# A change to a kernel

A Trainium2 kernel in raw Bass. Each change is traced through the code before it is run; then its result is given, and at the end why.

## The inputs

The reference program's inputs, by name, type and shape:

~~~text
L0_attn_hidden_states: float32 [1, 1024, 512]
L0_attn_Wq_a: float32 [512, 192]
L0_attn_q_a_ln_w: float32 [192]
L0_attn_Wq_b: float32 [192, 6144]
L0_attn_Wkv_a: float32 [512, 128]
L0_attn_kv_a_ln_w: float32 [64]
L0_attn_Wkv_b: float32 [64, 8192]
L0_attn_Wo: float32 [4096, 512]
L0_ffn_gate_w: float32 [1792, 512]
L0_ffn_gate_su: float32 [1792, 4]
L0_ffn_gate_sv: float32 [4, 512]
L0_ffn_up_w: float32 [1792, 512]
L0_ffn_up_su: float32 [1792, 4]
L0_ffn_up_sv: float32 [4, 512]
L0_ffn_down_w: float32 [512, 1792]
L0_ffn_down_su: float32 [512, 4]
L0_ffn_down_sv: float32 [4, 1792]
L1_attn_attn_qkvw: float32 [512, 1536]
L1_attn_attn_qkvb: float32 [1536]
L1_attn_attn_ow: float32 [512, 512]
L1_attn_attn_ob: float32 [512]
L1_ffn_qweight: int32 [512, 512]
L1_ffn_scales: float32 [8192, 1]
L1_ffn_zeros: float32 [8192, 1]
L1_ffn_bias: float32 [512]
~~~

## The kernel

This version passes the check below. Parts that the changes do not touch are left out, as marked.

~~~python
import concourse.bass as bass
from concourse import mybir
from contextlib import ExitStack
F32 = mybir.dt.float32
F32R = mybir.dt.float32r
BF16 = mybir.dt.bfloat16
I32 = mybir.dt.int32
ALU = mybir.AluOpType
ACT = mybir.ActivationFunctionType
AX = mybir.AxisListType
P = 128
S = 1024
D = 512
NT = S // P
ND = D // P
BANK = 512
NHALF = S // BANK
LN_EPS = 1e-5
H = 32
QR, CR = 192, 64
NOPE, ROPE, VD = 128, 64, 128
PAIRS = H // 2
RMS_EPS = 1e-6
MLA_SCALE = float((NOPE + ROPE) ** -0.5)
PACK = 2 * (2 * P + CR + CR + D)
INNER = 1792
NI = INNER // P
# ... lines 28 to 30 left out
HD = 16
# ... lines 32 to 34 left out
def wait(engine, semaphore, value):
    if isinstance(value, int) and value <= 0:
        return
    engine.wait_ge(semaphore, value)
def norm_block(nc, name, x, hT, ident, project=None, out_dram=None, x_dram=None, scalar_work=None, vector_work=None,
               projected=None, hT_dram=None):
    with ExitStack() as ctx:
        sem = lambda n: ctx.enter_context(nc.semaphore(f"{name}_{n}"))
        sb = lambda n, s, d=F32: ctx.enter_context(nc.sbuf_tensor(f"{name}_{n}", s, d))
        var_ready, std_ready, dve_done = sem("var_ready"), sem("std_ready"), sem("dve_done")
# ... lines 45 to 47 left out
            h_ready, ht_ready, ht_used = sem("h_ready"), sem("ht_ready"), sem("ht_used")
# ... lines 49 to 55 left out
        py = [ctx.enter_context(nc.psum_tensor(f"{name}_py{i}", [P, D], F32)) for i in range(2)]
        pt = [ctx.enter_context(nc.psum_tensor(f"{name}_pt{i}", [P, ND, P], F32)) for i in range(2)]
        stats, mv = sb("stats", [P, 2, 6]), sb("mv", [P, 2, 2])
        std, rstd = sb("std", [P, 2]), sb("rstd", [P, 2])
        eps = sb("eps", [P, 1])
        yn, hn = sb("yn", [P, D]), sb("hn", [P, 2, D])
        block = ctx.enter_context(nc.Block())
        norms = (project is not None) + (hT is not None)
# ... lines 64 to 66 left out
            def _(sp):
                for n, (first, end) in enumerate(x_tiles):
                    sp.dma_start(x[:, first:end, :], x_dram[first * P:end * P, :].rearrange("(t p) d -> p t d", p=P)
                                 ).then_inc(x_in[n], 16)
# ... lines 71 to 87 left out
        def _(act):
# ... lines 89 to 92 left out
            for t in range(NT):
                while n < min(norms * (t + 1) + ahead, norms * NT):
                    act.wait_ge(var_ready, n + 1)
                    nc.scalar.activation(std[:, n % 2:n % 2 + 1], mv[:, n % 2, 1:2], ACT.Sqrt,
                                         bias=eps[:, 0:1]).then_inc(std_ready, 1)
# ... lines 98 to 105 left out
        def _(dve):
            done = [0]
            def then(instruction):
                done[0] += 1
                instruction.then_inc(dve_done, 1)
                dve.wait_ge(dve_done, done[0])
            def moments(n, src):
                then(nc.vector.bn_stats(stats[:, n % 2, :], src))
                nc.vector.bn_aggr(mv[:, n % 2, :], stats[:, n % 2, :]).then_inc(var_ready, 1)
            def reciprocal(n):
                dve.wait_ge(std_ready, n + 1)
                then(nc.vector.reciprocal(rstd[:, n % 2:n % 2 + 1], std[:, n % 2:n % 2 + 1]))
# ... lines 118 to 138 left out
            def put_h(t):
                if hT is not None:
                    n = norms * (t + 1) - 1
                    reciprocal(n)
                    wait(dve, ht_ready, t - 1)
                    nc.vector.tensor_scalar(hn[:, t % 2, :], x[:, t, :], mv[:, n % 2, 0:1], rstd[:, n % 2:n % 2 + 1],
                                            ALU.subtract, ALU.mult).then_inc(h_ready, 1)
            def lower(t):
                dve.wait_ge(hT_hi_ready, t + 1)
                tokens = slice(t * P, (t + 1) * P)
                nc.vector.tensor_tensor(hT[1][:, :, tokens], pt[t % 2][:], hT[0][:, :, tokens].bitcast(F32), ALU.subtract
                                        ).then_inc(ht_used, 1)
# ... lines 151 to 172 left out
        if out_dram is not None:
            def store_hT(sp, t):
                sp.wait_ge(ht_used, t + 1)
                tokens = slice(t * P, (t + 1) * P)
                sp.dma_start(hT_dram[:, :, tokens], hT[:, :, tokens]).then_inc(x_out, 16)
            @block.sync
            def _(sp):
                for t in range(NT):
                    sp.wait_ge(x_ready, t + 1)
                    sp.dma_start(out_dram[t * P:(t + 1) * P, :], x[:, t, :]).then_inc(x_out, 16)
                    if hT_dram is not None and t:
                        store_hT(sp, t - 1)
# ... lines 185 to 315 stand in the diff
            def then(instruction):
# ... lines 317 to 377 stand in the diff
        sb = lambda n, s, d=F32: ctx.enter_context(nc.sbuf_tensor(f"mh_{n}", s, d))
        w = sb("w", [P, PACK])
        w_q = w[:, 0:4 * P].rearrange("p (e r) -> p e r", e=2)
        w_k = w[:, 4 * P:4 * P + 2 * CR].rearrange("p (e c) -> p e c", e=2)
# ... lines 382 to 392 left out
        mask, ident_bf = sb("mask", [P, P], BF16), sb("ident_bf", [P, P], BF16)
# ... lines 394 to 401 left out
        hi_ready, lo_ready = sem("hi_ready"), sem("lo_ready")
# ... lines 403 to 405 left out
        block = ctx.enter_context(nc.Block())
# ... lines 407 to 420 left out
        before = lambda i, e: (i, 0) if e == 1 else None if isinstance(i, int) and i == 0 else (i - 1, 1)
# ... lines 422 to 424 left out
        def _(sp):
# ... lines 426 to 428 left out
            def load_rotary(i, e):
                wait(sp, lo_ready, 2 * i + e - 1)
                rows = split_rows(e)[1]
# ... lines 432 to 478 left out
                    nc.tensor.matmul(out, q_hi[e][:, q], m["kt_hi"][e][:, k], start=True, stop=False)
                    nc.tensor.matmul(out, q_hi[e][:, q], m["kt_lo"][e][:, k], start=False, stop=False)
                    last = nc.tensor.matmul(out, q_lo[e][:, q], m["kt_hi"][e][:, k], start=False, stop=not diagonal)
# ... lines 482 to 485 left out
            def turn(i, e, t):
                wait(pe, probs_ready, NT * head(i, e) + t + 1)
                for g in turns_of(t):
                    wait(pe, turn_lo_ready, NTURN * head(i, e) + g - 1)
                    for n, j in enumerate(TURNS[g][1]):
                        last = nc.tensor.transpose(turn_ps[g % 2][:, n, :], probs[:, t % 2, j * P:(j + 1) * P], ident[:])
                    last.then_inc(turns_ready, 1)
# ... lines 493 to 498 left out
                        last = nc.tensor.matmul(mix_ps[:, q0:2 * P], m["values"][:, j, :], part[:, pair % 2, j, q0:2 * P],
                                                start=j == 0 and part is turned_hi,
                                                stop=j == 2 * pair + 1 and part is turned_lo)
# ... lines 502 to 553 left out
            def upper(i, e):
                wait(act, scores_ready, NT * (head(i, e) - 1))
                if e == 0:
                    wait(act, prep_used, 4 * i + 4)
                wait(act, pe_in[e], 16 * (i + 1))
                nc.scalar.copy(q_hi[e][:], q32[e][:]).then_inc(hi_ready, 1)
# ... lines 560 to 616 left out
            nc.vector.tensor_copy(mask[:], m["mask"][:]).then_inc(consts, 1)
            nc.vector.tensor_copy(ident_bf[:], ident[:]).then_inc(consts, 1)
            def lower(i, e):
                wait(dve, hi_ready, head(i, e) + 1)
                nc.vector.tensor_tensor(q_lo[e][:], q32[e][:], q_hi[e][:].bitcast(F32), ALU.subtract).then_inc(lo_ready, 1)
# ... lines 622 to 682 left out
        sem = lambda n: ctx.enter_context(nc.semaphore(f"mo_{n}"))
        sb = lambda n, s, d=F32: ctx.enter_context(nc.sbuf_tensor(f"mo_{n}", s, d))
# ... lines 685 to 700 left out
            def _(sp):
                sp.dma_start(spread_f[:], io["spread_mla"]).then_inc(spread_in, 16)
# ... lines 703 to 726 left out
            def lower(engine, ops, n):
                quarter = slice(n * QUARTER, (n + 1) * QUARTER)
                engine.wait_ge(w_hi_ready, n + 1)
                ops.tensor_tensor(w_lo[:, quarter, :], w_out[:, quarter, :], w_hi[:, quarter, :].bitcast(F32), ALU.subtract)
            @block.gpsimd
            def _(pool):
                lower(pool, nc.gpsimd, 0)
                lower(pool, nc.gpsimd, 1)
# ... lines 735 to 747 left out
        hT = w_out[:, NT:2 * NT, :].rearrange("p a n -> p (a n)").rearrange("p (k s) -> p k s", k=ND)
# ... lines 749 to 757 left out
        def project(pe, t, out):
            pe.wait_ge(a_lo_ready, t + 1)
            products = [(a, w, i) for i in range(PAIRS) for a, w in ((a_hi, w_hi), (a_hi, w_lo), (a_lo, w_hi))]
            for n, (a, w, i) in enumerate(products):
                last = nc.tensor.matmul(out[:], a[:, t % 2, i, :], w[:, i, :], start=n == 0, stop=n == len(products) - 1)
            return last
# ... lines 764 to 770 left out
        sem = lambda s: ctx.enter_context(nc.semaphore(f"ff_{s}"))
        sb = lambda n, s, dt=F32: ctx.enter_context(nc.sbuf_tensor(f"ff_{n}", s, dt))
# ... lines 773 to 778 left out
        hT = d[:, NI - ND:NI, :]
# ... lines 780 to 790 left out
        sv_ready, scale_ready, scaled, hi_ready, split = (sem(s) for s in ("sv_ready", "scale_ready", "scaled", "hi_ready", "split"))
        gate_ready, up_ready, gated_ready, d_ready = sem("gate_ready"), sem("up_ready"), sem("gated_ready"), sem("d_ready")
        block = ctx.enter_context(nc.Block())
        half_of = lambda h: slice(h * BANK, (h + 1) * BANK)
        last = NI // 2 - 1
# ... lines 796 to 804 left out
        def _(pool):
            nc.gpsimd.memset(sides_f[:, RIGHT:SIDES], 0.0).then_inc(cleared, 1)
# ... lines 807 to 810 left out
            def load(it, a):
                wait(sp, split, it - 1)
                sp.dma_start(w[:, a, :], io["w_inner"][bass.ds(it * P, P), :]).then_inc(w_in[a], 16)
# ... lines 814 to 859 left out
            def upper(it, a):
                wait(act, scaled, it + 1)
                wait(act, up_ready, 2 * it - 2)
                nc.scalar.copy(w_hi[:, a, :], w[:, a, 0:2 * D])
                nc.scalar.copy(down_hi[:, bass.ds(it, 1), :].rearrange("p a n -> p (a n)"), w[:, a, 2 * D:3 * D]
                               ).then_inc(hi_ready, 1)
# ... lines 866 to 926 left out
        sem = lambda s: ctx.enter_context(nc.semaphore(f"ai_{s}"))
        sb = lambda n, s, dt=F32: ctx.enter_context(nc.sbuf_tensor(f"ai_{n}", s, dt))
        w = [spare[:, 2 * c:2 * c + 2, :].rearrange("p a n -> p (a n)").rearrange("p (k n) -> p k n", k=ND) for c in range(3)]
        values = [spare[:, 6 + i, :].rearrange("p (h r) -> p h r", h=H) for i in range(2)]
        full = spare[:, 8:10, :].rearrange("p a n -> p (a n)").rearrange("p (a n) -> p a n", n=BANK)
        bias_qk, bias_v = sb("bias_qk", [P, 2 * ND]), sb("bias_v", [P, D])
        ps = [ctx.enter_context(nc.psum_tensor(f"ai_ps{i}", [P, BANK], F32)) for i in range(4)]
        w_in, bias_in = [sem(f"w_in{c}") for c in range(3)], sem("bias_in")
        w_hi_ready, w_ready, ready, full_ready, hi_ready, lo_ready = (sem(s) for s in (
            "w_hi_ready", "w_ready", "ready", "full_ready", "hi_ready", "lo_ready"))
        part_out, v_ready, v_out = [sem(f"part_out{i}") for i in range(3)], sem("v_ready"), [sem(f"v_out{i}") for i in range(2)]
        block = ctx.enter_context(nc.Block())
        NQK = 2 * ND * NHALF
        of = lambda part, c: part[:, ND * c:ND * (c + 1), :]
# ... lines 941 to 981 left out
            def upper(c):
                act.wait_ge(w_in[c], 16)
                nc.scalar.copy(of(w_hi, c), w[c]).then_inc(w_hi_ready, 1)
# ... lines 985 to 996 left out
            def lower(c):
                dve.wait_ge(w_hi_ready, c + 1)
                nc.vector.tensor_tensor(of(w_lo, c), w[c], of(w_hi, c).bitcast(F32), ALU.subtract).then_inc(w_ready, 1)
# ... lines 1000 to 1019 left out
def mha_heads(nc, io, ident, scratch, later):
    with ExitStack() as ctx:
        sem = lambda s: ctx.enter_context(nc.semaphore(f"ah_{s}"))
        sb = lambda n, s, dt=F32: ctx.enter_context(nc.sbuf_tensor(f"ah_{n}", s, dt))
# ... lines 1024 to 1028 left out
        raw, codes = sb("raw", [P, ND, D]), sb("codes", [P, ND, D], I32)
# ... lines 1030 to 1039 left out
        later_in, pool_done = sem("later_in"), sem("pool_done")
        stacks_in = [sem(f"stacks_in{i}") for i in range(2)]
        v_in = [sem(f"v_in{i}") for i in range(2)]
        max_ready, max_taken, row_max_ready, turned, minus_ready, max_row_in = (sem(s) for s in (
            "max_ready", "max_taken", "row_max_ready", "turned", "minus_ready", "max_row_in"))
        scores_ready, probs_ready, mixed, out_taken = (sem(s) for s in ("scores_ready", "probs_ready", "mixed", "out_taken"))
        block = ctx.enter_context(nc.Block())
        NUNIT = NHALF * NT
        MAX_FROM, MAX_BESIDE = 3, (1, 2, 3)
# ... lines 1049 to 1057 left out
        before = lambda r, a: (r, 0) if a == 1 else None if isinstance(r, int) and r == 0 else (r - 1, 1)
# ... lines 1059 to 1109 left out
            def then(instruction):
                n[0] += 1
                instruction.then_inc(pool_done, 1)
                pool.wait_ge(pool_done, n[0])
# ... lines 1114 to 1117 left out
            then(nc.gpsimd.tensor_copy(later["bias"][0][:], bias_f[:]))
            nc.gpsimd.tensor_tensor(later["bias"][1][:], bias_f[:], later["bias"][0][:].bitcast(F32), ALU.subtract)
            then(nc.gpsimd.tensor_copy(later["w_out"][0][:], raw[:]))
            then(nc.gpsimd.tensor_tensor(later["w_out"][1][:], raw[:], later["w_out"][0][:].bitcast(F32), ALU.subtract))
# ... lines 1122 to 1232 left out
        def _(dve):
# ... lines 1234 to 1240 left out
            def join_max(r, a):
# ... lines 1242 to 1244 left out
                flat = half_max[:].rearrange("p h t two -> p (h t) two")
# ... lines 1246 to 1256 left out
def mha_ratios(nc, io, scratch, c_hi, c_lo):
    with ExitStack() as ctx:
        sem = lambda s: ctx.enter_context(nc.semaphore(f"ar_{s}"))
        sb = lambda n, s, dt=F32: ctx.enter_context(nc.sbuf_tensor(f"ar_{n}", s, dt))
# ... lines 1261 to 1264 left out
        ps = [ctx.enter_context(nc.psum_tensor(f"ar_ps{i}", [P, BANK], F32)) for i in range(4)]
        loads, c_in = sem("loads"), sem("c_in")
        ready, spreads, c_ready, c_hi_ready = (sem(s) for s in ("ready", "spreads", "c_ready", "c_hi_ready"))
        block = ctx.enter_context(nc.Block())
        pieces = [(k, slice(half * BANK, (half + 1) * BANK)) for k in range(ND) for half in range(NHALF)]
        @block.sync
        def _(sp):
            sp.dma_start(sums[:], scratch["ctx"][:, HD, :]).then_inc(loads, 16)
            sp.dma_start(select_f[:], io["select_mha"]).then_inc(loads, 16)
            heads = P // HD
            for k in range(ND):
                for h in range(heads):
                    sp.dma_start(c[h * HD:(h + 1) * HD, k, :], scratch["ctx"][heads * k + h, 0:HD, :]).then_inc(c_in, 16)
        @block.tensor
        def _(pe):
            pe.wait_ge(ready, 4)
            for n, (k, cols) in enumerate(pieces):
                wait(pe, c_ready, n - 3)
                nc.tensor.matmul(ps[n % 4][:], select[:, k, :], rows_hi[:, cols], start=True, stop=False)
                nc.tensor.matmul(ps[n % 4][:], select[:, k, :], rows_lo[:, cols], start=False, stop=True).then_inc(spreads, 1)
        @block.scalar
        def _(act):
            act.wait_ge(loads, 32)
            nc.scalar.copy(select[:], select_f[:]).then_inc(ready, 1)
            act.wait_ge(ready, 2)
            nc.scalar.copy(rows_hi[:], inverse[:]).then_inc(ready, 1)
            for n, (k, cols) in enumerate(pieces):
                act.wait_ge(c_ready, n + 1)
                nc.scalar.copy(c_hi[:, k, cols], c[:, k, cols]).then_inc(c_hi_ready, 1)
        @block.vector
        def _(dve):
            dve.wait_ge(loads, 32)
            nc.vector.reciprocal(inverse[:], sums[:]).then_inc(ready, 1)
            dve.wait_ge(ready, 3)
            nc.vector.tensor_tensor(rows_lo[:], inverse[:], rows_hi[:].bitcast(F32), ALU.subtract).then_inc(ready, 1)
            dve.wait_ge(c_in, 16 * H)
            def lower(n):
                k, cols = pieces[n]
                dve.wait_ge(c_hi_ready, n + 1)
                nc.vector.tensor_tensor(c_lo[:, k, cols], c[:, k, cols], c_hi[:, k, cols].bitcast(F32), ALU.subtract)
            for n, (k, cols) in enumerate(pieces):
                dve.wait_ge(spreads, n + 1)
                nc.vector.tensor_tensor(c[:, k, cols], c[:, k, cols], ps[n % 4][:], ALU.mult).then_inc(c_ready, 1)
# ... lines 1308 to 1324 stand in the diff
        ident = sb("ident", [P, P])
        x_dram_out = nc.dram_tensor("x_scratch", (S, D), F32, kind="Internal").ap()
        hT_dram = nc.dram_tensor("hT_scratch", (P, ND, S), F32, kind="Internal").ap()
        scratch = {"qk": nc.dram_tensor("qk_scratch", (2, 2 * D, S), F32, kind="Internal").ap(),
# ... lines 1329 to 1336 stand in the diff
            w_out = sb("w_out", [P, PAIRS, D])
            sums = sb("sums", [P, H, NT])
            with ExitStack() as part:
                sb = lambda n, s, dt=F32: part.enter_context(nc.sbuf_tensor(n, s, dt))
                m = {"peT": peT, "w_out": w_out, "sums": sums,
                     "q1_hi": sb("q1_hi", [P, S], F32R), "q1_lo": sb("q1_lo", [P, S], F32R), "q2": sb("q2", [P, S], F32R),
                     "kt_hi": [sb(f"kt_hi{e}", [P, S], F32R) for e in range(2)],
# ... lines 1344 to 1353 stand in the diff
                return
        x = ctx.enter_context(nc.sbuf_tensor("x", [P, NT, D], F32))
        with ExitStack() as layer:
            sb = lambda n, s, dt=F32: layer.enter_context(nc.sbuf_tensor(n, s, dt))
# ... lines 1358 to 1362 left out
            d_hi_ready, d_lo_ready, used = (layer.enter_context(nc.semaphore(f"fp_{n}")) for n in ("d_hi", "d_lo", "used"))
            def scalar_work(act, t):
                wait(act, used, t - 1)
                nc.scalar.copy(d_hi[:, t % 2, :, :], d[:, :, t * P:(t + 1) * P]).then_inc(d_hi_ready, 1)
            def vector_work(dve, t):
                dve.wait_ge(d_hi_ready, t + 1)
                nc.vector.tensor_tensor(d_lo[:, t % 2, :, :], d[:, :, t * P:(t + 1) * P],
                                        d_hi[:, t % 2, :, :].bitcast(F32), ALU.subtract).then_inc(d_lo_ready, 1)
            def project(pe, t, out):
                pe.wait_ge(d_lo_ready, t + 1)
                products = [(a, w, i) for i in range(NI) for a, w in ((d_hi, down_hi), (d_hi, down_lo), (d_lo, down_hi))]
                for n, (a, w, i) in enumerate(products):
                    last = nc.tensor.matmul(out[:], a[:, t % 2, i, :], w[:, i, :], start=n == 0, stop=n == len(products) - 1)
                return last
# ... lines 1377 to 1383 left out
        with ExitStack() as layer:
# ... lines 1385 to 1387 left out
                     "bias": parts("bias", [1, 2, D]), "ones": sb("ones", [1, P], F32R)}
# ... lines 1389 to 1391 left out
            def linear(source, weights, bias):
                def project(pe, t, out):
# ... lines 1394 to 1407 left out
def layouts(i):
# ... lines 1409 to 1411 left out
    wq = a["L0_attn_Wq_b"].reshape(QR, H, NOPE + ROPE)
# ... lines 1413 to 1418 left out
                                   wkv[:, :, NOPE:].transpose(1, 2, 0), wo)]
    qw, kw = a["L0_attn_q_a_ln_w"], a["L0_attn_kv_a_ln_w"]
    one = np.ones((CR,), np.float32)
    w_a = np.concatenate([a["L0_attn_Wq_a"], a["L0_attn_Wkv_a"]], 1)
# ... lines 1423 to 1429 stand in the diff
    mask = np.where(below, np.float32(-1e30), np.float32(0))
    rows = np.arange(P)
    spread_mla = np.zeros((H, PAIRS, P), np.float32)
    for n in range(PAIRS):
# ... lines 1434 to 1436 left out
        select_mha[k * (P // HD) + rows // HD, k, rows] = 1
    qkv_b = a["L1_attn_attn_qkvb"]
    return {
        "x": c(a["L0_attn_hidden_states"].reshape(S, D)), "ident": np.eye(P, dtype=np.float32),
# ... lines 1441 to 1447 stand in the diff
                                     a["L0_ffn_down_w"].T.reshape(NI, P, D)], 2).reshape(NI * P, 3 * D)),
        "sides": c(np.concatenate([a["L0_ffn_gate_su"].T, a["L0_ffn_up_su"].T, a["L0_ffn_down_su"].T,
                                   a["L0_ffn_gate_sv"], a["L0_ffn_up_sv"], a["L0_ffn_down_sv"]], 1)),
# ... lines 1451 to 1457 left out
def kernel(**inputs):
# ... lines 1459 to 1463 left out
    io = {k[3:]: nc.dram_tensor(k, v.shape, mybir.dt.from_np(v.dtype), kind="ExternalInput").ap() for k, v in arrays.items()}
# ... lines 1465 to 1468 left out
~~~

## The check

Each version is built for the chip and then run in the instruction-level simulator with its race detector on. The run must end, and the outputs must be finite and agree with the reference within bounds. A version can fail by a data race, a semaphore race, a deadlock, NaN or inf, wrong values, a read of memory that it has not written, or a refusal by the build. The simulator fills memory that was never written with NaN and refuses most reads of bytes that still belong to an earlier tile.

## Change 1, to the kernel above

~~~diff
--- before.py
+++ after.py
@@ -185,131 +185,193 @@
                 if hT_dram is not None:
                     store_hT(sp, NT - 1)
                 sp.wait_ge(x_out, 16 * NT * (1 if hT_dram is None else 2))
-def mla_inputs(nc, io, hT, ident, m):
+def front(nc, io, ident, m, rows_scratch):
     with ExitStack() as ctx:
-        sem = lambda n: ctx.enter_context(nc.semaphore(f"mi_{n}"))
-        sb = lambda n, s, d=F32: ctx.enter_context(nc.sbuf_tensor(f"mi_{n}", s, d))
+        sem = lambda n: ctx.enter_context(nc.semaphore(f"fr_{n}"))
+        sb = lambda n, s, d=F32: ctx.enter_context(nc.sbuf_tensor(f"fr_{n}", s, d))
+        NCH = H * ROPE // BANK
+        HPC = BANK // ROPE
+        NROT = NT * NCH
+        BATCH = 2
+        NB = NT // BATCH
+        HN = 4
+        flat = lambda ap: ap.rearrange("p a n -> p (a n)")
+        w_pe = flat(m["peT"][:, 0:4, :]).rearrange("p (a n) -> p a n", a=2)
+        x = flat(m["peT"][:, 4:8, :]).rearrange("p (t d) -> p t d", d=D)
+        hT = flat(m["w_out"][:, 0:ND * S // D, :]).rearrange("p (k s) -> p k s", k=ND)
+        spare = flat(m["w_out"][:, ND * S // D:2 * ND * S // D, :])
+        raw = spare[:, 0:NT * (QR + CR + ROPE)].rearrange("p (t n) -> p t n", t=NT)
+        qn = spare[:, NT * (QR + CR + ROPE):].rearrange("p (t n) -> p t n", t=NT)
         w_a = sb("w_a", [P, ND, QR + CR + ROPE])
-        w_pe = m["peT"][:, 0:4, :].rearrange("p a n -> p (a n)").rearrange("p (a n) -> p a n", a=2)
         w_pe_hi, w_pe_lo = sb("w_pe_hi", [P, 2, H * ROPE], F32R), sb("w_pe_lo", [P, 2, H * ROPE], F32R)
         cos, sin = sb("cos", [P, NT, ROPE]), sb("sin", [P, NT, ROPE])
-        squares = sb("squares", [P, QR])
-        ssq, std, rstd = sb("ssq", [P, 2, 2]), sb("std", [P, 2, 2]), sb("rstd", [P, 2, 2])
-        eps = sb("eps", [P, 1])
-        qn = sb("qn", [P, 2, QR])
-        ck = sb("ck", [P, 2, 3 * CR])
-        rope_k = sb("rope_k", [P, 2, ROPE])
+        hn = sb("hn", [P, HN, D])
+        stats, mv = sb("stats", [P, NT, 6]), sb("mv", [P, NT, 2])
+        ln_std, ln_rstd, ln_eps = sb("ln_std", [P, NT]), sb("ln_rstd", [P, NT]), sb("ln_eps", [P, 1])
+        squares = sb("squares", [P, 2, QR + CR])
+        ssq, std, rstd = sb("ssq", [P, 2, NT]), sb("std", [P, 2, NT]), sb("rstd", [P, 2, NT])
+        q_eps, k_eps = sb("q_eps", [P, 1]), sb("k_eps", [P, 1])
+        ck = sb("ck", [P, NT, 3 * CR])
+        rope_k = sb("rope_k", [P, NT, 2, ROPE])
         rope_a, rope_b = sb("rope_a", [P, 2, BANK]), sb("rope_b", [P, 2, BANK])
         q_pe = sb("q_pe", [P, 4, BANK])
-        full = m["w_out"][:, ND * S // D:2 * ND * S // D, :].rearrange("p a n -> p (a n)").rearrange("p (a n) -> p a n", n=S)
-        kt32, qn32 = full[:, 0:2, :], full[:, 2:4, :]
-        down = [ctx.enter_context(nc.psum_tensor(f"mi_down{i}", [P, BANK], F32)) for i in range(2)]
-        turned = [ctx.enter_context(nc.psum_tensor(f"mi_turned{i}", [P, 4, P], F32)) for i in range(2)]
-        pq = [ctx.enter_context(nc.psum_tensor(f"mi_pq{i}", [P, BANK], F32)) for i in range(2)]
-        loads = sem("loads")
-        down_ready = sem("down_ready")
-        ssq_ready, std_ready = sem("ssq_ready"), sem("std_ready")
-        tok_ready, turned_ready, turned_used = sem("tok_ready"), sem("turned_ready"), sem("turned_used")
-        dve_done, parts_hi, parts_ready = sem("dve_done"), sem("parts_hi"), sem("parts_ready")
-        w_hi_ready, w_ready = sem("w_hi_ready"), sem("w_ready")
-        eps_set = w_ready
-        pq_ready, pq_used = sem("pq_ready"), sem("pq_used")
+        ps = [ctx.enter_context(nc.psum_tensor(f"fr_ps{i}", [P, BANK], F32)) for i in range(8)]
+        pt = [ps[i][:].rearrange("p (k n) -> p k n", k=ND) for i in range(2)]
+        down, turn = ps[2:4], ps[4:6]
+        pq, turned = ps[0:4], [ps[i][:].rearrange("p (k n) -> p k n", k=4) for i in range(6, 8)]
+        x_in = [sem(f"x_in{n}") for n in range(1 + NT // 2)]
+        ident_in, w_a_in, tables_in, scales_in, w_pe_in, rest_in = (sem(s) for s in (
+            "ident_in", "w_a_in", "tables_in", "scales_in", "w_pe_in", "rest_in"))
+        var_ready, ln_std_ready, h_ready, ht_ready, ht_used = (sem(s) for s in (
+            "var_ready", "ln_std_ready", "h_ready", "ht_ready", "ht_used"))
+        eps_set, dve_done, pool_done = sem("eps_set"), sem("dve_done"), sem("pool_done")
+        down_ready, ssq_ready, down_used, std_ready = sem("down_ready"), sem("ssq_ready"), sem("down_used"), sem("std_ready")
+        tok_ready, turn_ready, hi_ready, parts_ready = sem("tok_ready"), sem("turn_ready"), sem("hi_ready"), sem("parts_ready")
+        w_ready, pq_ready, pq_used = sem("w_ready"), sem("pq_ready"), sem("pq_used")
         pe_ready, pt_ready, pt_used = sem("pe_ready"), sem("pt_ready"), sem("pt_used")
         block = ctx.enter_context(nc.Block())
-        n_loads = 11
-        NCH = H * ROPE // BANK
-        HPC = BANK // ROPE
+        tile_of = lambda t: slice(t * P, (t + 1) * P)
+        tokens_of = lambda b: slice(b * BATCH * P, (b + 1) * BATCH * P)
         @block.sync
         def _(sp):
-            for dst, src in ((w_a[:], io["w_a"]), (cos[:], io["cos"]), (sin[:], io["sin"]),
-                             (m["qw1"][:], io["qw1"]), (m["qw2"][:], io["qw2"]),
-                             (w_pe[:, 0, :], io["w_pe"][0:P, :]), (w_pe[0:QR - P, 1, :], io["w_pe"][P:QR, :]),
-                             (w_pe[QR - P:P, 1, :], io["w_pe"][P:QR, :]),
-                             (m["kw"][:], io["kw"]), (m["kw2"][:], io["kw2"]), (m["mask"][:], io["mask"])):
-                sp.dma_start(dst, src).then_inc(loads, 16)
+            rows = io["x"].rearrange("(t p) d -> p t d", p=P)
+            sp.dma_start(x[:, 0:1, :], rows[:, 0:1, :]).then_inc(x_in[0], 16)
+            sp.dma_start(ident[:], io["ident"]).then_inc(ident_in, 16)
+            sp.dma_start(x[:, 1:2, :], rows[:, 1:2, :]).then_inc(x_in[1], 16)
+            sp.dma_start(w_a[:], io["w_a"]).then_inc(w_a_in, 16)
+            for t in range(2, NT, 2):
+                sp.dma_start(x[:, t:t + 2, :], rows[:, t:t + 2, :]).then_inc(x_in[1 + t // 2], 16)
+            for dst, src in ((cos[:], io["cos"]), (sin[:], io["sin"])):
+                sp.dma_start(dst, src).then_inc(tables_in, 16)
+            for dst, src in ((m["qw1"][:], io["qw1"]), (m["qw2"][:], io["qw2"]), (m["kw"][:], io["kw"])):
+                sp.dma_start(dst, src).then_inc(scales_in, 16)
+            for dst, src in ((w_pe[:, 0, :], io["w_pe"][0:P, :]), (w_pe[0:QR - P, 1, :], io["w_pe"][P:QR, :]),
+                             (w_pe[QR - P:P, 1, :], io["w_pe"][P:QR, :])):
+                sp.dma_start(dst, src).then_inc(w_pe_in, 16)
+            for dst, src in ((m["kw2"][:], io["kw2"]), (m["mask"][:], io["mask"]), (rows_scratch, io["rows_01"])):
+                sp.dma_start(dst, src).then_inc(rest_in, 16)
+            sp.wait_ge(rest_in, 48)
         @block.tensor
         def _(pe):
-            pe.wait_ge(loads, 16 * n_loads)
+            def turn_h(t):
+                pe.wait_ge(h_ready, t + 1)
+                wait(pe, ht_used, t - 1)
+                for k in range(ND):
+                    last = nc.tensor.transpose(pt[t % 2][:, k, :], hn[:, t % HN, k * P:(k + 1) * P], ident[:])
+                last.then_inc(ht_ready, 1)
             def project(t):
-                wait(pe, tok_ready, t - 1)
+                pe.wait_ge(ht_used, t + 1)
+                wait(pe, down_used, t - 1)
                 for k in range(ND):
-                    last = nc.tensor.matmul(down[t % 2][:, 0:QR + CR + ROPE], hT[:, k, t * P:(t + 1) * P],
+                    last = nc.tensor.matmul(down[t % 2][:, 0:QR + CR + ROPE], hT[:, k, tile_of(t)],
                                             w_a[:, k, :], start=k == 0, stop=k == ND - 1)
                 last.then_inc(down_ready, 1)
-            def turn(t):
-                pe.wait_ge(tok_ready, t + 1)
-                wait(pe, turned_used, t - 1)
-                nc.tensor.transpose(turned[t % 2][:, 0, :], qn[:, t % 2, 0:P], ident[:])
-                nc.tensor.transpose(turned[t % 2][0:QR - P, 1, :], qn[:, t % 2, P:QR], ident[:])
-                nc.tensor.transpose(turned[t % 2][:, 2, :], ck[:, t % 2, 0:P], ident[:])
-                nc.tensor.transpose(turned[t % 2][:, 3, :], ck[:, t % 2, CR:CR + P], ident[:]).then_inc(turned_ready, 1)
-            project(0)
-            for t in range(NT):
-                if t + 1 < NT:
-                    project(t + 1)
-                turn(t)
+            def turn_parts(b):
+                pe.wait_ge(tok_ready, b + 1)
+                wait(pe, parts_ready, b)
+                for n in range(BATCH):
+                    t = b * BATCH + n
+                    of = lambda kind: slice((2 * (kind % 2) + n) * P, (2 * (kind % 2) + n + 1) * P)
+                    nc.tensor.transpose(turn[0][:, of(0)], qn[:, t, 0:P], ident[:])
+                    nc.tensor.transpose(turn[0][0:QR - P, of(1)], qn[:, t, P:QR], ident[:])
+                    nc.tensor.transpose(turn[1][:, of(2)], ck[:, t, 0:P], ident[:])
+                    last = nc.tensor.transpose(turn[1][:, of(3)], ck[:, t, CR:CR + P], ident[:])
+                last.then_inc(turn_ready, 1)
             def rotary(n):
                 t, c = divmod(n, NCH)
-                wait(pe, pq_used, n - 1)
-                tokens, cols = slice(t * P, (t + 1) * P), slice(c * BANK, (c + 1) * BANK)
+                if n == 0:
+                    pe.wait_ge(w_ready, 1)
+                    pe.wait_ge(down_used, NT)
+                    pe.wait_ge(ht_used, NT)
+                if c == 0:
+                    pe.wait_ge(parts_ready, t // BATCH + 1)
+                wait(pe, pq_used, n - 3)
+                tokens, cols = tile_of(t), slice(c * BANK, (c + 1) * BANK)
                 for k, (q, weights) in enumerate((
                         (m["q1_hi"][:, tokens], w_pe_hi[:, 0, cols]), (m["q1_hi"][:, tokens], w_pe_lo[:, 0, cols]),
                         (m["q1_lo"][:, tokens], w_pe_hi[:, 0, cols]), (m["q2"][:, tokens], w_pe_hi[:, 1, cols]),
-                        (m["q2"][0:QR - P, tokens], w_pe_lo[0:QR - P, 1, cols]))):
-                    last = nc.tensor.matmul(pq[n % 2][:], q, weights, start=k == 0, stop=k == 4)
+                        (m["q2"][:, tokens], w_pe_lo[:, 1, cols]))):
+                    last = nc.tensor.matmul(pq[n % 4][:], q, weights, start=k == 0, stop=k == 4)
                 last.then_inc(pq_ready, 1)
             def turn_pe(n):
-                t, c = divmod(n, NCH)
                 pe.wait_ge(pe_ready, n + 1)
                 wait(pe, pt_used, n - 1)
                 for a in range(4):
                     last = nc.tensor.transpose(turned[n % 2][:, a, :], q_pe[:, n % 4, a * P:(a + 1) * P], ident[:])
                 last.then_inc(pt_ready, 1)
-            pe.wait_ge(w_ready, 2)
-            pe.wait_ge(parts_ready, NT)
-            for n in range(NT * NCH):
+            pe.wait_ge(ident_in, 16)
+            turn_h(0)
+            pe.wait_ge(w_a_in, 16)
+            for t in range(NT):
+                if t + 1 < NT:
+                    turn_h(t + 1)
+                project(t)
+                if t % 2 and t >= 3:
+                    turn_parts((t - 3) // 2)
+            for n in range(NROT):
                 rotary(n)
-                if n >= 2:
-                    turn_pe(n - 2)
-            turn_pe(NT * NCH - 2)
-            turn_pe(NT * NCH - 1)
+                if n == 2:
+                    turn_parts(NB - 1)
+                if n >= 3:
+                    turn_pe(n - 3)
+            for n in range(NROT - 3, NROT):
+                turn_pe(n)
         @block.scalar
         def _(act):
-            act.wait_ge(loads, 16 * n_loads)
-            act.wait_ge(eps_set, 1)
-            def norms(t):
+            def ln_root(t):
+                act.wait_ge(var_ready, t + 1)
+                nc.scalar.activation(ln_std[:, t:t + 1], mv[:, t, 1:2], ACT.Sqrt, bias=ln_eps[:, 0:1]).then_inc(ln_std_ready, 1)
+            def take_h(t):
+                act.wait_ge(ht_ready, t + 1)
+                nc.scalar.copy(hT[:, :, tile_of(t)], pt[t % 2]).then_inc(ht_used, 1)
+            def take_down(t):
                 act.wait_ge(down_ready, t + 1)
-                nc.scalar.activation(squares[:], down[t % 2][:, 0:QR], ACT.Square,
-                                     accum_out=ssq[:, t % 2, 0:1]).then_inc(ssq_ready, 1)
-                act.wait_ge(ssq_ready, 2 * t + 1)
-                nc.scalar.activation(squares[:, 0:CR], down[t % 2][:, QR:QR + CR], ACT.Square,
-                                     accum_out=ssq[:, t % 2, 1:2]).then_inc(ssq_ready, 1)
-                act.wait_ge(ssq_ready, 2 * t + 2)
-                nc.scalar.activation(std[:, t % 2, 0:1], ssq[:, t % 2, 0:1], ACT.Sqrt, scale=1.0 / QR,
-                                     bias=eps[:, 0:1])
-                nc.scalar.activation(std[:, t % 2, 1:2], ssq[:, t % 2, 1:2], ACT.Sqrt, scale=1.0 / CR,
-                                     bias=eps[:, 0:1]).then_inc(std_ready, 1)
-            nc.scalar.copy(w_pe_hi[:], w_pe).then_inc(w_hi_ready, 1)
-            norms(0)
-            for t in range(NT):
-                if t + 1 < NT:
-                    norms(t + 1)
-                act.wait_ge(turned_ready, t + 1)
-                tt = slice(t * P, (t + 1) * P)
-                nc.scalar.mul(qn32[:, 0, tt], turned[t % 2][:, 0, :], m["qw1"][:, 0:1])
-                nc.scalar.mul(qn32[0:QR - P, 1, tt], turned[t % 2][0:QR - P, 1, :], m["qw2"][:, 0:1])
-                nc.scalar.mul(kt32[:, 0, tt], turned[t % 2][:, 2, :], m["kw"][:, 0:1])
-                nc.scalar.mul(kt32[:, 1, tt], turned[t % 2][:, 3, :], m["kw"][:, 1:2]).then_inc(turned_used, 1)
-                act.wait_ge(turned_used, t + 1)
-                nc.scalar.copy(m["q1_hi"][:, tt], qn32[:, 0, tt])
-                nc.scalar.copy(m["q2"][0:QR - P, tt], qn32[0:QR - P, 1, tt])
+                wait(act, ssq_ready, 2 * (t - 1))
+                nc.scalar.activation(squares[:, t % 2, 0:QR], down[t % 2][:, 0:QR], ACT.Square,
+                                     accum_out=ssq[:, 0, t:t + 1]).then_inc(ssq_ready, 1)
+                nc.scalar.activation(squares[:, t % 2, QR:QR + CR], down[t % 2][:, QR:QR + CR], ACT.Square,
+                                     accum_out=ssq[:, 1, t:t + 1]).then_inc(ssq_ready, 1)
+                nc.scalar.copy(raw[:, t, :], down[t % 2][:, 0:QR + CR + ROPE]).then_inc(down_used, 1)
+            def roots(b):
+                now = slice(b * BATCH, (b + 1) * BATCH)
+                act.wait_ge(ssq_ready, 2 * BATCH * (b + 1))
+                nc.scalar.activation(std[:, 0, now], ssq[:, 0, now], ACT.Sqrt, scale=1.0 / (QR * MLA_SCALE ** 2),
+                                     bias=q_eps[:, 0:1])
+                nc.scalar.activation(std[:, 1, now], ssq[:, 1, now], ACT.Sqrt, scale=1.0 / CR, bias=k_eps[:, 0:1]
+                                     ).then_inc(std_ready, 1)
+            def upper(b):
+                tt = tokens_of(b)
+                act.wait_ge(turn_ready, b + 1)
+                if b == 0:
+                    act.wait_ge(scales_in, 48)
+                nc.scalar.mul(m["q1_hi"][:, tt], turn[0][:, 0:2 * P], m["qw1"][:, 0:1])
+                nc.scalar.mul(m["q2"][0:QR - P, tt], turn[0][0:QR - P, 2 * P:4 * P], m["qw2"][:, 0:1])
                 for e in range(2):
-                    last = nc.scalar.copy(m["kt_hi"][e][:, tt], kt32[:, e, tt])
-                last.then_inc(parts_hi, 1)
-            for n in range(NT * NCH):
+                    last = nc.scalar.mul(m["kt_hi"][e][:, tt], turn[1][:, 2 * e * P:2 * (e + 1) * P], m["kw"][:, e:e + 1])
+                last.then_inc(hi_ready, 1)
+            def take_pe(n):
                 t, c = divmod(n, NCH)
                 act.wait_ge(pt_ready, n + 1)
-                nc.scalar.copy(m["peT"][:, 4 * c:4 * c + 4, t * P:(t + 1) * P], turned[n % 2][:]).then_inc(pt_used, 1)
+                nc.scalar.copy(m["peT"][:, 4 * c:4 * c + 4, tile_of(t)], turned[n % 2]).then_inc(pt_used, 1)
+            act.wait_ge(eps_set, 1)
+            for t in range(HN - 1):
+                ln_root(t)
+            for t in range(NT):
+                take_h(t)
+                if t + HN - 1 < NT:
+                    ln_root(t + HN - 1)
+                if t:
+                    take_down(t - 1)
+                if t and t % 2 == 0:
+                    roots(t // 2 - 1)
+                if t >= 4 and t % 2 == 0:
+                    upper(t // 2 - 2)
+            take_down(NT - 1)
+            roots(NB - 1)
+            upper(NB - 2)
+            upper(NB - 1)
+            for n in range(NROT):
+                take_pe(n)
         @block.vector
         def _(dve):
             done = [0]
@@ -317,61 +379,103 @@
                 done[0] += 1
                 instruction.then_inc(dve_done, 1)
                 dve.wait_ge(dve_done, done[0])
-            nc.vector.memset(eps[:], RMS_EPS).then_inc(eps_set, 1)
-            dve.wait_ge(loads, 16 * n_loads)
-            def rotate(dst_a, dst_b, src, heads, t):
-                pairs = lambda ap: ap.rearrange("p (h i two) -> p h i two", h=heads, two=2)
-                table = lambda tab: tab[:, t, :].unsqueeze(1).to_broadcast([P, heads, ROPE])
-                s4 = lambda tab: table(tab).rearrange("p h (i two) -> p h i two", two=2)
-                nc.vector.tensor_tensor(dst_a.rearrange("p (h r) -> p h r", h=heads), src.rearrange("p (h r) -> p h r", h=heads),
-                                        table(cos), ALU.mult)
-                nc.vector.tensor_tensor(pairs(dst_b)[:, :, :, 0], pairs(src)[:, :, :, 1], s4(sin)[:, :, :, 0], ALU.mult)
-                return nc.vector.tensor_tensor(pairs(dst_b)[:, :, :, 1], pairs(src)[:, :, :, 0], s4(sin)[:, :, :, 1],
-                                               ALU.mult)
-            def lower(t):
-                dve.wait_ge(parts_hi, t + 1)
-                tt = slice(t * P, (t + 1) * P)
-                for dst, src, upper in ((m["q1_lo"][:, tt], qn32[:, 0, tt], m["q1_hi"][:, tt]),
-                                        (m["q2"][QR - P:P, tt], qn32[0:QR - P, 1, tt], m["q2"][0:QR - P, tt]),
-                                        (m["kt_lo"][0][:, tt], kt32[:, 0, tt], m["kt_hi"][0][:, tt]),
-                                        (m["kt_lo"][1][:, tt], kt32[:, 1, tt], m["kt_hi"][1][:, tt])):
-                    last = nc.vector.tensor_tensor(dst, src, upper.bitcast(F32), ALU.subtract)
+            def moments(t):
+                if t < 2 or t % 2 == 0:
+                    dve.wait_ge(x_in[t if t < 2 else 1 + t // 2], 16)
+                then(nc.vector.bn_stats(stats[:, t, :], x[:, t, :]))
+                nc.vector.bn_aggr(mv[:, t, :], stats[:, t, :]).then_inc(var_ready, 1)
+            def put_h(t):
+                dve.wait_ge(ln_std_ready, t + 1)
+                then(nc.vector.reciprocal(ln_rstd[:, t:t + 1], ln_std[:, t:t + 1]))
+                wait(dve, ht_ready, t - HN + 1)
+                nc.vector.tensor_scalar(hn[:, t % HN, :], x[:, t, :], mv[:, t, 0:1], ln_rstd[:, t:t + 1],
+                                        ALU.subtract, ALU.mult).then_inc(h_ready, 1)
+            def norm_parts(b):
+                now = slice(b * BATCH, (b + 1) * BATCH)
+                dve.wait_ge(down_used, BATCH * (b + 1))
+                if b == 0:
+                    dve.wait_ge(tables_in, 32)
+                k_pe = raw[:, now, QR + CR:QR + CR + ROPE]
+                by_two = lambda ap: ap.rearrange("p t (i two) -> p t i two", two=2)
+                nc.vector.tensor_tensor(rope_k[:, now, 0, :], k_pe, cos[:, now, :], ALU.mult)
+                then(nc.vector.tensor_tensor(rope_k[:, now, 1, :], k_pe, sin[:, now, :], ALU.mult))
+                dve.wait_ge(std_ready, b + 1)
+                then(nc.vector.reciprocal(rstd[:, :, now], std[:, :, now]))
+                for two in range(2):
+                    nc.vector.tensor_tensor(by_two(ck[:, now, CR:2 * CR])[:, :, :, two], by_two(rope_k[:, now, 0, :])[:, :, :, two],
+                                            by_two(rope_k[:, now, 1, :])[:, :, :, 1 - two], ALU.add)
+                for t in range(b * BATCH, (b + 1) * BATCH):
+                    latent = raw[:, t, QR:QR + CR].unsqueeze(1).to_broadcast([P, 2, CR])
+                    outer = ck[:, t, :].rearrange("p (a c) -> p a c", c=CR)[:, 0:3:2, :]
+                    nc.vector.tensor_scalar(outer, latent, rstd[:, 1, t:t + 1], None, ALU.mult)
+                    last = nc.vector.tensor_scalar(qn[:, t, :], raw[:, t, 0:QR], rstd[:, 0, t:t + 1], None, ALU.mult)
+                last.then_inc(tok_ready, 1)
+                dve.wait_ge(tok_ready, b + 1)
+                then(nc.vector.tensor_copy(m["values"][:, now, 0:CR], ck[:, now, 0:CR]))
+                nc.vector.tensor_tensor(m["values"][:, now, CR:2 * CR], ck[:, now, 0:CR],
+                                        m["values"][:, now, 0:CR].bitcast(F32), ALU.subtract)
+            def lower(b):
+                dve.wait_ge(hi_ready, b + 1)
+                tt = tokens_of(b)
+                for dst, src, scale, upper in (
+                        (m["q1_lo"][:, tt], turn[0][:, 0:2 * P], m["qw1"][:, 0:1], m["q1_hi"][:, tt]),
+                        (m["q2"][QR - P:P, tt], turn[0][0:QR - P, 2 * P:4 * P], m["qw2"][:, 0:1], m["q2"][0:QR - P, tt]),
+                        (m["kt_lo"][0][:, tt], turn[1][:, 0:2 * P], m["kw"][:, 0:1], m["kt_hi"][0][:, tt]),
+                        (m["kt_lo"][1][:, tt], turn[1][:, 2 * P:4 * P], m["kw"][:, 1:2], m["kt_hi"][1][:, tt])):
+                    last = nc.vector.scalar_tensor_tensor(dst, src, scale, upper.bitcast(F32), ALU.mult, ALU.subtract)
                 last.then_inc(parts_ready, 1)
-            dve.wait_ge(w_hi_ready, 1)
-            nc.vector.tensor_tensor(w_pe_lo[:], w_pe, w_pe_hi[:].bitcast(F32), ALU.subtract).then_inc(w_ready, 1)
-            for t in range(NT):
-                dve.wait_ge(std_ready, t + 1)
-                wait(dve, turned_ready, t - 1)
-                then(nc.vector.reciprocal(rstd[:, t % 2, :], std[:, t % 2, :]))
-                then(rotate(rope_k[:, 0, :], rope_k[:, 1, :], down[t % 2][:, QR + CR:QR + CR + ROPE], 1, t))
-                nc.vector.tensor_tensor(ck[:, t % 2, CR:2 * CR], rope_k[:, 0, :], rope_k[:, 1, :], ALU.add)
-                latent = down[t % 2][:, QR:QR + CR].unsqueeze(1).to_broadcast([P, 2, CR])
-                outer = lambda ap: ap.rearrange("p (a c) -> p a c", c=CR)[:, 0:3:2, :]
-                nc.vector.tensor_scalar(outer(ck[:, t % 2, :]), latent, rstd[:, t % 2, 1:2], None, ALU.mult)
-                then(nc.vector.tensor_scalar(qn[:, t % 2, :], down[t % 2][:, 0:QR], rstd[:, t % 2, 0:1], MLA_SCALE,
-                                             ALU.mult, ALU.mult))
-                then(nc.vector.tensor_copy(m["values"][:, t, 0:CR], ck[:, t % 2, 0:CR]))
-                nc.vector.tensor_tensor(m["values"][:, t, CR:2 * CR], ck[:, t % 2, 0:CR],
-                                        m["values"][:, t, 0:CR].bitcast(F32), ALU.subtract).then_inc(tok_ready, 1)
-                if t:
-                    lower(t - 1)
-            lower(NT - 1)
-            for n in range(NT * NCH):
+            def rotate(n):
                 t, c = divmod(n, NCH)
                 dve.wait_ge(pq_ready, n + 1)
                 wait(dve, pe_ready, n - 1)
-                rotate(rope_a[:, n % 2, :], rope_b[:, n % 2, :], pq[n % 2][:], HPC, t).then_inc(pq_used, 1)
+                heads = lambda ap: ap.rearrange("p (h r) -> p h r", h=HPC)
+                table = lambda tab: tab[:, t, :].unsqueeze(1).to_broadcast([P, HPC, ROPE])
+                nc.vector.tensor_tensor(heads(rope_a[:, n % 2, :]), heads(pq[n % 4][:]), table(cos), ALU.mult)
+                nc.vector.tensor_tensor(heads(rope_b[:, n % 2, :]), heads(pq[n % 4][:]), table(sin), ALU.mult
+                                        ).then_inc(pq_used, 1)
+            nc.vector.memset(ln_eps[:], LN_EPS)
+            nc.vector.memset(q_eps[:], RMS_EPS / MLA_SCALE ** 2)
+            nc.vector.memset(k_eps[:], RMS_EPS).then_inc(eps_set, 1)
+            moments(0)
+            for t in range(NT):
+                if t + 1 < NT:
+                    moments(t + 1)
+                put_h(t)
+                if t >= 4:
+                    b = (t - 4) // 2
+                    if t % 2 == 0:
+                        norm_parts(b)
+                    else:
+                        lower(b)
+            norm_parts(2)
+            lower(2)
+            norm_parts(3)
+            rotate(0)
+            rotate(1)
+            lower(3)
+            for n in range(2, NROT):
+                rotate(n)
         @block.gpsimd
         def _(pool):
-            for n in range(NT * NCH):
-                t, c = divmod(n, NCH)
+            half = QR - P
+            nc.gpsimd.memset(w_pe_lo[half:P, 1, :].bitcast(F32), 0.0).then_inc(pool_done, 1)
+            pool.wait_ge(pool_done, 1)
+            pool.wait_ge(w_pe_in, 48)
+            nc.gpsimd.tensor_copy(w_pe_hi[:], w_pe).then_inc(pool_done, 1)
+            pool.wait_ge(pool_done, 2)
+            nc.gpsimd.tensor_tensor(w_pe_lo[:, 0, :], w_pe[:, 0, :], w_pe_hi[:, 0, :].bitcast(F32), ALU.subtract
+                                    ).then_inc(pool_done, 1)
+            pool.wait_ge(pool_done, 3)
+            nc.gpsimd.tensor_tensor(w_pe_lo[0:half, 1, :], w_pe[0:half, 1, :], w_pe_hi[0:half, 1, :].bitcast(F32), ALU.subtract
+                                    ).then_inc(w_ready, 1)
+            for n in range(NROT):
                 pool.wait_ge(pq_used, n + 1)
                 wait(pool, pt_ready, n - 3)
-                dst = q_pe[:, n % 4, :].rearrange("p (a two r) -> p a two r", two=2, r=ROPE)
-                view = lambda ap: ap.rearrange("p (a two r) -> p a two r", two=2, r=ROPE)
-                a, b = view(rope_a[:, n % 2, :]), view(rope_b[:, n % 2, :])
-                nc.gpsimd.tensor_tensor(dst[:, :, 0, :], a[:, :, 1, :], b[:, :, 1, :], ALU.add)
-                nc.gpsimd.tensor_tensor(dst[:, :, 1, :], a[:, :, 0, :], b[:, :, 0, :], ALU.add).then_inc(pe_ready, 1)
+                by_two = lambda ap: ap.rearrange("p (i two) -> p i two", two=2)
+                for two in range(2):
+                    last = nc.gpsimd.tensor_tensor(by_two(q_pe[:, n % 4, :])[:, :, two], by_two(rope_a[:, n % 2, :])[:, :, two],
+                                                   by_two(rope_b[:, n % 2, :])[:, :, 1 - two], ALU.add)
+                last.then_inc(pe_ready, 1)
 def mla_heads(nc, io, ident, m):
     with ExitStack() as ctx:
         sem = lambda n: ctx.enter_context(nc.semaphore(f"mh_{n}"))
@@ -1308,17 +1412,6 @@
                 if n:
                     lower(n - 1)
             lower(len(pieces) - 1)
-class Loads:
-    def __init__(self, nc, semaphore):
-        self.nc, self.semaphore, self.count = nc, semaphore, 0
-    def __call__(self, *pairs):
-        with self.nc.Block() as block:
-            @block.sync
-            def _(sp):
-                for dst, src in pairs:
-                    sp.dma_start(dst, src).then_inc(self.semaphore, 16)
-                    self.count += 16
-                sp.wait_ge(self.semaphore, self.count)
 def two_layers(nc, io, out_dram, upto=4):
     with ExitStack() as ctx:
         sb = lambda n, s, dt=F32: ctx.enter_context(nc.sbuf_tensor(n, s, dt))
@@ -1329,8 +1422,6 @@
                    "rows_01": nc.dram_tensor("rows_01_scratch", (2, 4 * S), F32, kind="Internal").ap(),
                    "ctx": nc.dram_tensor("ctx_scratch", (H, HD + 1, S), F32, kind="Internal").ap(),
                    "v": nc.dram_tensor("v_scratch", (S, H * 2 * HD), F32, kind="Internal").ap()}
-        load = Loads(nc, ctx.enter_context(nc.semaphore("loads")))
-        load((ident[:], io["ident"]), (scratch["rows_01"], io["rows_01"]))
         with ExitStack() as layer:
             sb = lambda n, s, dt=F32: layer.enter_context(nc.sbuf_tensor(n, s, dt))
             peT = sb("peT", [P, PAIRS, S])
@@ -1344,10 +1435,7 @@
                      "kt_lo": [sb(f"kt_lo{e}", [P, S], F32R) for e in range(2)],
                      "values": sb("values", [P, NT, 2 * CR], F32R), "qw1": sb("qw1", [P, 1]), "qw2": sb("qw2", [QR - P, 1]),
                      "kw": sb("kw", [P, 2]), "kw2": sb("kw2", [P, 1]), "mask": sb("mask", [P, P])}
-                hT = w_out[:, 0:ND * S // D, :].rearrange("p a n -> p (a n)").rearrange("p (k s) -> p k s", k=ND)
-                with nc.sbuf_tensor("x_first", [P, NT, D], F32) as x:
-                    norm_block(nc, "n0", x, hT, ident, x_dram=io["x"])
-                mla_inputs(nc, io, hT, ident, m)
+                front(nc, io, ident, m, scratch["rows_01"])
                 mla_heads(nc, io, ident, m)
             mla_output(nc, io, ident, peT, w_out, sums, x_dram_out, hT_dram, out_dram if upto == 1 else None)
             if upto == 1:
@@ -1423,7 +1511,7 @@
     angle_f = np.float32(1.0) / np.float32(10000.0) ** (np.arange(0, ROPE, 2, dtype=np.float32) / np.float32(ROPE))
     angle = np.outer(np.arange(S, dtype=np.float32), angle_f.astype(np.float32)).astype(np.float32)
     cos = np.repeat(np.cos(angle), 2, 1).astype(np.float32)
-    sin = np.repeat(np.sin(angle), 2, 1).astype(np.float32) * np.tile(np.array([-1, 1], np.float32), ROPE // 2)
+    sin = np.repeat(np.sin(angle), 2, 1).astype(np.float32) * np.tile(np.array([1, -1], np.float32), ROPE // 2)
     by_tile = lambda m: c(m.reshape(-1, P, m.shape[1]).transpose(1, 0, 2))
     inner = lambda k: a[k].T.reshape(ND, P, NI, P).transpose(2, 1, 0, 3).reshape(NI, P, D)
     below = np.arange(P)[:, None] < np.arange(P)[None, :]
@@ -1441,7 +1529,7 @@
         "w_a": by_tile(w_a), "cos": by_tile(cos), "sin": by_tile(sin),
         "qw1": c(qw[:P, None]), "qw2": c(qw[P:, None]), "kw2": c(np.concatenate([kw, kw])[:, None]),
         "kw": c(np.stack([np.concatenate([kw, one]), np.concatenate([one, kw])], 1)),
-        "w_pe": c(wq[:, :, NOPE:].reshape(QR, H * ROPE)),
+        "w_pe": c(wq[:, :, NOPE:].reshape(QR, PAIRS, 2, ROPE)[:, :, ::-1].reshape(QR, H * ROPE)),
         "w_pairs": c(np.concatenate(packed, 2).reshape(PAIRS * P, PACK)),
         "mask": mask, "spread_mla": spread_mla, "select_mha": select_mha,
         "w_inner": c(np.concatenate([inner("L0_ffn_gate_w"), inner("L0_ffn_up_w"),
~~~

### Trace

1. The hunks, in order.
- Hunk 1: `mla_inputs` becomes `front`, merging the first norm block with the MLA input work. `x`, `w_pe`, `hT`, `raw` and `qn` alias `peT` and `w_out`. Eight PSUM tensors `ps` are shared by `pt`, `down`, `turn`, `pq` and `turned`. New semaphores include `var_ready`, `ln_std_ready`, `h_ready`, `ht_ready`, `ht_used`, `down_used`, `tok_ready`, `turn_ready`, `hi_ready` and `parts_ready`. The programs of SP, PE, ACT, DVE and Pool are all new.
- Hunk 2: the DVE and Pool bodies (`moments`, `put_h`, `norm_parts`, `lower`, `rotate`, the weight split on Pool).
- Hunk 3: class `Loads` goes.
- Hunk 4: the `load(...)` of `ident` and `rows_01` goes.
- Hunk 5: `norm_block("n0")` and `mla_inputs` give way to `front(nc, io, ident, m, scratch["rows_01"])`.
- Hunks 6 and 7: the sign of `sin` flips, and each pair of heads in `w_pe` is swapped.

2. Views. `hT` is `w_out[:, 0:8, :]`, 4096 words, equal to 4*1024. `spare` is `w_out[:, 8:16, :]`, 4096 words: `raw` takes 8*320 = 2560 and `qn` takes 8*192 = 1536, together exactly 4096. `w_pe` is 4*1024 = 2*2048 and `x` is 4*1024 = 8*512. All shapes close.

3. Does SBUF hold it? Outer tensors in bytes per partition: `peT` 65536, `w_out` 32768, `sums` 1024, `q1_hi`/`q1_lo`/`q2` 12288, the four `kt` 16384, `values` 4096, `mask` and `ident` 1024, and four small ones at 32 each, 128. That is 133248.
`front`: `w_a` 5120, `w_pe_hi`/`w_pe_lo` 32768, `cos`/`sin` 4096, `hn` 8192, `stats` 192, `mv` 64, the three `ln_` tensors 96, `squares` 2048, `ssq`/`std`/`rstd` 192, two eps 64, `ck` 6144, `rope_k` 4096, `rope_a`/`rope_b` 8192, `q_pe` 8192. That is 79456.
The total is 212704. The Trainium skill's SBUF page gives about 208 KiB usable, about 212,800 bytes. It fits, with about 100 bytes over. PSUM is 8 tensors of one 2 KiB bank each, exactly 8 banks.

4. Loads. `x_in` has 1 + 4 = 5 semaphores; SP uses 0, 1, then `1 + t // 2` = 2, 3, 4 for t = 2, 4, 6, and `moments` waits on the same indices. `ident` is awaited by `pe.wait_ge(ident_in, 16)`, the tables by DVE at 32, the scales by ACT at 48, `w_pe` by Pool at 48, and the rest by SP at 48. Each group is awaited only at its full total, so a shared semaphore is safe. The removed `load` leaves no wait behind in the printed lines.

5. Reuse of `peT`. `take_pe(0)` writes `peT[:, 0:4, 0:128]`, over `w_pe`. It follows `pt_ready`, `pe_ready`, `pq_ready` and `pe.wait_ge(w_ready, 1)`, and Pool increments `w_ready` on its last split, after waiting on the earlier ones. `take_pe(1)` writes over `x`; PE has by then waited for `h_ready` 8. Both close.

6. Start of the norm pipeline. DVE runs `moments(0)`, then in trip t runs `moments(t + 1)` and `put_h(t)`. ACT runs `ln_root(0..2)`, needing `var_ready` 1, 2, 3.
- DVE t = 0: `moments(1)` gives 2; `put_h(0)` needs `ln_std_ready` 1, available.
- DVE t = 1: `moments(2)` gives 3, so `ln_root(2)` runs.
- DVE t = 3: `moments(4)` gives 5; `put_h(3)` needs `ln_std_ready` 4, from `ln_root(3)` in ACT trip 0 after `take_h(0)`, which needs `ht_ready` 1. That is available.
- `put_h(4)` reuses `hn` slot 0 and waits for `ht_ready` 1. It closes.

7. Middle trips: can `norm_parts(0)` in DVE trip 4 run? It needs `down_used` 2 and `std_ready` 1. ACT trip 2 runs `take_h(2)`, `ln_root(5)`, `take_down(1)`, `roots(0)`. `ln_root(5)` needs `var_ready` 6, which `moments(5)` gives earlier in DVE trip 4. So `norm_parts(0)` finishes and `tok_ready` becomes 1. PE reaches `turn_parts(0)` after `project(3)`, which needs `ht_used` 4 from `take_h(3)` in ACT trip 3; that comes before that trip's `ln_root(6)`. Then `turn_ready` becomes 1.

8. DVE trip 5 runs `moments(6)`, so `var_ready` is 7, then `put_h(5)`, whose `ln_std_ready` 6 came from ACT trip 2. Then t is odd, b = (5 - 4) // 2 = 0, and `lower(0)` begins with `dve.wait_ge(hi_ready, b + 1)`, which is `hi_ready` 1.

Who gives `hi_ready` 1? Only `upper(0)`, issued by ACT under `if t >= 4 and t % 2 == 0: upper(t // 2 - 2)`, thus in ACT trip 4. Does ACT get that far? ACT trip 3: `take_h(3)`, `ln_root(6)` on `var_ready` 7 (available), `take_down(2)`. ACT trip 4: `take_h(4)` needs `ht_ready` 5, available from `turn_h(4)`. Next, `if t + HN - 1 < NT` is 4 + 3 = 7 < 8, true, so `ln_root(7)` runs `act.wait_ge(var_ready, t + 1)`, which is `var_ready` 8.

`var_ready` is incremented only by `bn_aggr` in `moments`. Eight increments need `moments(7)`, issued at the head of DVE trip 6. DVE stands in trip 5, in `lower(0)`. On ACT, `ln_root(7)` stands before `take_down(3)`, `roots(1)` and `upper(0)`; the wait is in ACT's own stream, so it holds everything after it.

The cycle: DVE `lower(0)` waits for `hi_ready` 1; ACT `upper(0)` is behind a wait for `var_ready` 8; `moments(7)` is behind `lower(0)`. No other engine increments either semaphore, and no timing changes the trip counts.

9. Could it be an off-by-one in reading `moments`? Before the loop there is one call, and trips 0 to 5 make six more: seven increments, 0 through 6. Eight is not reached. The finding stands.

10. Remaining places, briefly. `pq` reuses banks 0 to 3 after waits on `down_used` 8 and `ht_used` 8. `turn` is guarded by `wait(pe, parts_ready, b)`. In `lower`, the PSUM tensor input is single, beside one SBUF tensor, as the PSUM page allows. `take_down` writes `raw` in the upper half of `w_out`, disjoint from `hT`. The padded matmul on `w_pe_lo[:, 1]` reads zeros in rows 64 to 127 from the Pool memset, ordered by `w_ready`. The `w_pe` head swap and the `sin` sign flip pair with the new `1 - two` indexing.

11. Weighing. The SBUF total is close but under the limit, and no printed operand is illegal. The cycle of step 8 is met on every schedule, before any rotary work and before any output. The forecast is that PE, ACT and DVE stop for ever during the norm pipeline, reported as a deadlock.

Verdict before the run: it deadlocks (chance of passing: 2 in 100).

### Result

The version deadlocked.

~~~text
DeadlockException: Deadlock detected!
simulate(): machine quiescent with 21 timeline(s) still parked — deadlock:
  core 0 I-1061: parked on SemWait { wait: SyncWait { sync_type: semaphore, id: 129, ant_name: Some("fr_pq_used"), wait_mode: sem_ge_imm, wait_value: Some(1), wait_reg: None }, receive_overhead_ns: 35 }
  core 0 I-1196: parked on SemWait { wait: SyncWait { sync_type: semaphore, id: 97, ant_name: Some("barrier_Pool_Activation_PE_DVE_SP_release"), wait_mode: sem_ge_imm, wait_value: Some(1), wait_reg: None }, receive_overhead_ns: 0 }
  core 0 I-147: parked on SemWait { wait: SyncWait { sync_type: semaphore, id: 113, ant_name: Some("fr_h_ready"), wait_mode: sem_ge_imm, wait_value: Some(7), wait_reg: None }, receive_overhead_ns: 12 }
  core 0 I-639: parked on SemWait { wait: SyncWait { sync_type: semaphore, id: 111, ant_name: Some("fr_var_ready"), wait_mode: sem_ge_imm, wait_value: Some(8), wait_reg: None }, receive_overhead_ns: 8 }
[cut]
~~~

## Why change 1 failed

Another version passed the same check. Against the failing version:

~~~diff
--- before.py
+++ after.py
@@ -186,8 +186,11 @@
                     store_hT(sp, NT - 1)
                 sp.wait_ge(x_out, 16 * NT * (1 if hT_dram is None else 2))
 def front(nc, io, ident, m, rows_scratch):
+    semaphores = []
+    def sem(name):
+        semaphores.append(nc.alloc_semaphore(name=f"fr_{name}"))
+        return semaphores[-1]
     with ExitStack() as ctx:
-        sem = lambda n: ctx.enter_context(nc.semaphore(f"fr_{n}"))
         sb = lambda n, s, d=F32: ctx.enter_context(nc.sbuf_tensor(f"fr_{n}", s, d))
         NCH = H * ROPE // BANK
         HPC = BANK // ROPE
@@ -354,12 +357,12 @@
                 act.wait_ge(pt_ready, n + 1)
                 nc.scalar.copy(m["peT"][:, 4 * c:4 * c + 4, tile_of(t)], turned[n % 2]).then_inc(pt_used, 1)
             act.wait_ge(eps_set, 1)
-            for t in range(HN - 1):
+            for t in range(2):
                 ln_root(t)
             for t in range(NT):
                 take_h(t)
-                if t + HN - 1 < NT:
-                    ln_root(t + HN - 1)
+                if t + 2 < NT:
+                    ln_root(t + 2)
                 if t:
                     take_down(t - 1)
                 if t and t % 2 == 0:
@@ -476,6 +479,8 @@
                     last = nc.gpsimd.tensor_tensor(by_two(q_pe[:, n % 4, :])[:, :, two], by_two(rope_a[:, n % 2, :])[:, :, two],
                                                    by_two(rope_b[:, n % 2, :])[:, :, 1 - two], ALU.add)
                 last.then_inc(pe_ready, 1)
+    nc.clear_and_free_semaphores(semaphores)
+    nc.all_engine_barrier()
 def mla_heads(nc, io, ident, m):
     with ExitStack() as ctx:
         sem = lambda n: ctx.enter_context(nc.semaphore(f"mh_{n}"))
~~~

DVE and ACT wait for each other, and each holds the other's increment later in its own stream. DVE makes one `moments` call before its loop and one per trip, so by trip 5 `var_ready` is 7. In that trip `lower(0)` runs `dve.wait_ge(hi_ready, b + 1)`, value 1. The matching increment is in `upper(0)`, in ACT trip 4. There `t + HN - 1` is 7, so `ln_root(7)` comes first and waits for `var_ready` 8. The eighth increment comes from `moments(7)` in DVE trip 6, behind `lower(0)`.

The message shows I-639 on `fr_var_ready` 8, and I-147 on `fr_h_ready` 7: `turn_h(6)` lacks `put_h(6)`, also in trip 6. DVE's own wait is not in the printed part; PE has passed `turn_h(5)`, so `put_h(5)` is done, and between it and `moments(7)` the code has only `lower(0)`'s wait for `hi_ready` 1.

The repair's `range(2)` and `ln_root(t + 2)` cure it. ACT trip 4 then asks for `var_ready` 7, which DVE trip 5 gives before `lower(0)`; `ln_root(7)` moves to ACT trip 5, behind `upper(0)`. The repair also allocates the semaphores with `nc.alloc_semaphore`, clears and frees them after the block and adds a barrier; those lines change no wait or increment of the cycle.

The rule comes from the code: a wait holds what follows it in its engine's stream. A chip would hang too (not run): the Trainium skill's page on debugging hangs names unsatisfiable semaphore waits as a cause.

The trace in hindsight. The forecast was right. Step 8 decided it by setting `ln_root(7)` on `var_ready` 8 ahead of `upper(0)`, with DVE held in `lower(0)`. Step 9's recount of seven `bn_aggr` increments by trip 5 agrees with the message. One sentence of step 10 is false in part: only the `sin` sign flip pairs with the `1 - two` indexing, which swaps neighbouring elements. The head swap in `w_pe` replaces the swap of heads that the old Pool adds made (`dst[:, :, 0, :]` from `a[:, :, 1, :]`). This does not touch the verdict. The SBUF sum recounts as 133248 + 79456 = 212704, leaving about 100 bytes of about 212,800; the run settles that the build accepted it, since the simulator started. The closings of step 5, and those of step 10 on `pq` and the padded matmul, concern rotary work, which this run never reached: Pool is parked on `fr_pq_used` 1. No second fault was named.

To carry over. When one engine prefetches a stage several trips ahead of a consumer loop, count, trip by trip, the semaphore value that the prefetch needs against what its producer has issued before its next wait on that same engine.
